# A change to a kernel

A Trainium2 kernel in raw Bass. Each change is traced through the code before it is run; then its result is given, and at the end why.

## The inputs

From the reference program:

~~~python
kernel_name = 'mk_gnn_resnorm_d1_gnn_r64_184bc8'
_drawn_inputs = setup_inputs
def setup_inputs(seed: int=0):
    np.random.seed(seed)
    _w = jnp.asarray
    def _rec_inputs():
        import jax
        import jax.numpy as jnp
        _gk = jax.random.key(seed)
        x = -0.0003713 + 1 * jax.random.normal(jax.random.fold_in(_gk, 1), (50000, 256), jnp.float32)
        src = jax.random.randint(jax.random.fold_in(_gk, 2), (25000,), 0, 50000, jnp.int32)
        dst = jnp.minimum((50000 * jax.random.uniform(jax.random.fold_in(_gk, 3), (25000,)) ** 2.0).astype(jnp.int32), 49999)
        _o = jnp.argsort(dst, stable=True)
        src = src[_o]
        dst = dst[_o]
        return (x, src, dst)
    x, src, dst = _rec_inputs()
    def _L0_gnn_setup():
        import jax, jax.numpy as jnp
        import numpy as np
        N = 50000
        E = 500000
        D = 256
        key = jax.random.key(seed)
        ks = jax.random.split(key, 12)
        s = 0.02
        x = jax.random.normal(ks[0], (N, D), dtype=jnp.float32)
        edge_index = jax.random.randint(ks[1], (2, E), 0, N, dtype=jnp.int64)
        W1 = jax.random.normal(ks[2], (D, 2 * D), dtype=jnp.float32) * s
        b1 = jax.random.normal(ks[3], (D,), dtype=jnp.float32) * s
        W2 = jax.random.normal(ks[4], (D, D), dtype=jnp.float32) * s
        b2 = jax.random.normal(ks[5], (D,), dtype=jnp.float32) * s
        w_ih = jax.random.normal(ks[6], (3 * D, D), dtype=jnp.float32) * s
        w_hh = jax.random.normal(ks[7], (3 * D, D), dtype=jnp.float32) * s
        b_ih = jax.random.normal(ks[8], (3 * D,), dtype=jnp.float32) * s
        b_hh = jax.random.normal(ks[9], (3 * D,), dtype=jnp.float32) * s
        gamma = jnp.ones((D,), dtype=jnp.float32)
        beta = jnp.zeros((D,), dtype=jnp.float32)
        return {'x': x, 'edge_index': edge_index, 'W1': W1, 'b1': b1, 'W2': W2, 'b2': b2, 'w_ih': w_ih, 'w_hh': w_hh, 'b_ih': b_ih, 'b_hh': b_hh, 'gamma': gamma, 'beta': beta}
    _L0_gnn_all = _L0_gnn_setup()
    _L0_gnn_in = {k: v for k, v in _L0_gnn_all.items() if k in ('W1', 'b1', 'W2', 'b2', 'w_ih', 'w_hh', 'b_ih', 'b_hh', 'gamma', 'beta')}
    del _L0_gnn_all
    return {'x': x, 'src': src, 'dst': dst, 'L0_gnn_W1': _L0_gnn_in['W1'], 'L0_gnn_b1': _L0_gnn_in['b1'], 'L0_gnn_W2': _L0_gnn_in['W2'], 'L0_gnn_b2': _L0_gnn_in['b2'], 'L0_gnn_w_ih': _L0_gnn_in['w_ih'], 'L0_gnn_w_hh': _L0_gnn_in['w_hh'], 'L0_gnn_b_ih': _L0_gnn_in['b_ih'], 'L0_gnn_b_hh': _L0_gnn_in['b_hh'], 'L0_gnn_gamma': _L0_gnn_in['gamma'], 'L0_gnn_beta': _L0_gnn_in['beta']}
def setup_inputs(seed=0):
    import zlib
    import numpy as np
    out = dict(_drawn_inputs(seed))
    spreads = {'L0_gnn_gamma': (1.0, 0.2), 'L0_gnn_beta': (0.0, 0.1)}
    factors = {'L0_gnn_W1': 7.12,
     'L0_gnn_b1': 8.0,
     'L0_gnn_W2': 6.92,
     'L0_gnn_b2': 8.0,
     'L0_gnn_w_ih': 6.696,
     'L0_gnn_b_ih': 5.35,
     'L0_gnn_b_hh': 8.0}
    for name, (base, spread) in spreads.items():
        noise = np.random.default_rng([zlib.crc32(name.encode()), seed]).standard_normal(out[name].shape)
        drawn = base * np.exp(spread * noise) if base else spread * noise
        out[name] = jnp.asarray(drawn.astype(out[name].dtype))
    for name, factor in factors.items():
        out[name] = (out[name] * factor).astype(out[name].dtype)
    return out
~~~

## The kernel

This version passes the check below. Parts that the changes do not touch are left out, as marked.

~~~python
from contextlib import ExitStack
import numpy as np
import concourse.bass as bass
from concourse import mybir
P = 128
D = 256
KC = D // P
G3 = 3 * D
NODES = 50000
EDGES = 25000
BLOCKS = 392
PAIRS = BLOCKS // 2
NODES_PAD = BLOCKS * P
TILES = 196
EDGES_PAD = TILES * P
QUAD = 4
SPAN = QUAD * P
LAG = 2 * QUAD
QU = 4
TURNS = PAIRS // QU
XE = 4
EU = 4
LOC = G3
HALF = G3 + 4
ROW = 2 * HALF
SLOTS = P - 2
NEVER = -32000.0
MAX_LEVELS = 200
EMPTY = float(1 << 20)
T_LOW = 8
CODE_EXP = 127 + 10 - 24
EPS_LN = 1e-5
EPS_CNT = 1e-8
C_IDENT, C_FROM, C_IOTA = 0, P, 2 * P
C_BLOCK = 3 * P
C_CODE = C_BLOCK + BLOCKS
C_PART = C_CODE + TILES
C_ROW = C_PART + 1
C_SLOT = C_ROW + TILES
C_ALL = C_SLOT + P
# ... lines 41 to 53 left out
def gnn_layer(nc, x, xt, src, dst, w1t, b1, w2, b2, wiht, whht, bih, bhh, gamma, beta, consts, out):
    f32, f32r, i32 = mybir.dt.float32, mybir.dt.float32r, mybir.dt.int32
    fp16 = mybir.dt.float16
    ACT, ALU = mybir.ActivationFunctionType, mybir.AluOpType
    ctx = ExitStack()
    with ctx:
        def sb(name, shape, dt=f32, until=ctx):
            return until.enter_context(nc.sbuf_tensor(name, shape, dt))
        def sem(name):
            return ctx.enter_context(nc.semaphore(name))
        def sems(name, n):
            return [sem(f"{name}{i}") for i in range(n)]
        messages = nc.dram_tensor("messages", [EDGES_PAD, ROW], f32, kind="Internal").ap()
        sums = [nc.dram_tensor(f"sums{h}", [PAIRS * P, ROW], f32, kind="Internal").ap() for h in range(2)]
        tile_blocks = nc.dram_tensor("tile_blocks", [TILES, P], fp16, kind="Internal").ap()
        slot_table = nc.dram_tensor("slot_table", [P * BLOCKS, 1], i32, kind="Internal").ap()
        counts = nc.dram_tensor("counts", [2, BLOCKS * P], f32, kind="Internal").ap()
# ... lines 71 to 92 left out
        before, put = sb("before", [P, ROW], f32r, until=early), sb("put", [P, ROW], f32r, until=early)
# ... lines 94 to 100 left out
        w1h, w1l = (sb(n, [P, 2 * KC, D], f32r, until=early) for n in ("w1h", "w1l"))
        xsrc, xdst = (sb(n, [P, XE, D], until=early) for n in ("xsrc", "xdst"))
        silh, sill = (sb(n, [P, 2, KC, SPAN], f32r, until=early) for n in ("silh", "sill"))
        wsh, wsl = sb("wsh", [P, KC, G3], f32r, until=early), sb("wsl", [P, KC, G3], f32r, until=early)
        b1s = sb("b1s", [P, KC], until=early)
        src_now, dst_now = sb("src_now", [P, 2, XE], i32, until=early), sb("dst_now", [P, 2, XE], i32, until=early)
        ohb, oha = sb("ohb", [P, 2, BLOCKS], fp16, until=early), sb("oha", [P, 1, P], fp16, until=early)
        ohl = sb("ohl", [P, 2, P], fp16, until=early)
        up_to_tile, later = sb("up_to_tile", [P, 2], until=early), sb("later", [P, 2], until=early)
        place_now = sb("place_now", [P, 2 * XE], i32, until=early)
        row_now = sb("row_now", [P, 2 * XE], i32, until=early)
        row_of = sb("row_of", [P, TILES], i32, until=early)
        near = sb("near", [P, 2, SPAN], fp16, until=early)
        same = sb("same", [P, P], fp16, until=early)
# ... lines 115 to 119 left out
        wih = sb("wih", [P, KC, G3], until=setup)
        parity, place, pairi, loci = (sb(n, [P, TILES], i32, until=setup) for n in ("parity", "place", "pairi", "loci"))
        blkt = sb("blkt", [P, 2, P], fp16, until=setup)
        pairf, parityf = sb("pairf", [P, TILES], until=setup), sb("parityf", [P, TILES], until=setup)
# ... lines 124 to 138 left out
        pn = [ctx.enter_context(nc.psum_tensor(f"banks{i}", [P, 2, 2, 512], f32)) for i in range(2)]
# ... lines 140 to 146 left out
        cn_ready, cn_mm, cn_cp, cn_put = sem("cn_ready"), sem("cn_mm"), sem("cn_cp"), sem("cn_put")
        idx_now = sem("idx_now")
        got_src, got_dst, e_stored = sems("got_src", XE), sems("got_dst", XE), sems("e_stored", EU)
        e_xt, e_hi, e_lo = sem("e_xt"), sem("e_hi"), sem("e_lo")
        e_hid, e_sil, e_sh, e_sl = sems("e_hid", KC), sems("e_sil", KC), sems("e_sh", KC), sems("e_sl", KC)
        e_g, e_gh, e_gl, e_loc = sems("e_g", 2), sems("e_gh", 2), sems("e_gl", 2), sem("e_loc")
        e_oh, e_cum, e_rank, e_one, e_tab = (sem(n) for n in ("e_oh", "e_cum", "e_rank", "e_one", "e_tab"))
        bt_mm, bt_cp, bt_put, e_later, e_slot = sem("bt_mm"), sem("bt_cp"), sem("bt_put"), sem("e_later"), sem("e_slot")
        got_near = sems("got_near", 2)
        e_place, placed, st_empty, st_put, st_got = sem("e_place"), sems("placed", 2 * XE), sem("st_empty"), sem("st_put"), sem("st_got")
        pool_passed, dve_passed, sp_passed = sem("pool_passed"), sem("dve_passed"), sem("sp_passed")
        tab_ready, rc_step, rc_ready = sem("tab_ready"), sem("rc_step"), sem("rc_ready")
        node_const, mg_zero = sem("node_const"), sem("mg_zero")
# ... lines 160 to 168 left out
        S = {n: sem(n) for n in names}
        def need(eng, s, value):
            if not isinstance(value, int) or value > 0:
                eng.wait_ge(s, value)
        def need_apart(eng, passed, s, value):
            need(eng, s, value)
            eng.sem_inc(passed)
        def slot(g, u):
            return g * 8 + u
        def ago(g, u, k):
            return g + (u - k) // 8, (u - k) % 8
        def quad(g, u):
            return g * 2 + u // QUAD
        def has_tile(g, u):
            return not isinstance(g, int) or 0 <= slot(g, u) < TILES
        def has_quad(g, u):
            return not isinstance(g, int) or 0 <= quad(g, u) < TILES // QUAD
        EDGE_SLOTS = TILES + LAG
        EDGE_HEAD = 12
        def edge_slots(eng, part, first=0, also=None):
            for n in range(first, EDGE_HEAD):
                part(n // 8, n % 8)
                if also is not None:
                    also(n)
            with eng.Fori(1, TILES // 8 - 1) as g:
                for v in range(8):
                    part(g + (4 + v) // 8, (4 + v) % 8)
            for n in range(TILES - 8, EDGE_SLOTS):
                part(n // 8, n % 8)
                if also is not None:
                    also(n)
        def nth(q, u):
            return (q if isinstance(q, int) else q - u) // QU + (0 if isinstance(q, int) else u // QU)
        def duo(q, u):
            return q // 2 + 1 if isinstance(q, int) else (q - u) // 2 + u // 2 + 1
        def node_turns(eng, parts, first, last):
            def step(q, u):
                for part, lag in parts:
                    if not isinstance(q, int) or 0 <= q + lag < PAIRS:
                        part(q + lag, (u + lag) % QU)
            head = QU * (-(min(lag for _, lag in parts) // QU) + 1)
            tail = PAIRS - QU * -(-max(lag for _, lag in parts) // QU)
            for q in range(first, head):
                step(q, q % QU)
            with eng.Fori(head // QU, tail // QU) as g:
                for u in range(QU):
                    step(g * QU + u, u)
            for q in range(tail, PAIRS + last):
                step(q, q % QU)
        block = ctx.enter_context(nc.Block())
        W_LOADS = 12
        N_IDX = 16
        RB_STEPS = 9
        CHUNKS = ((0, P), (P, 2 * P), (2 * P, 3 * P), (3 * P, BLOCKS))
        def store_counts(eng, c):
            b0, b1 = CHUNKS[c]
            eng.dma_start(counts[:, b0 * P:b1 * P].rearrange("r (b l) -> b r l", l=P),
                          count_rows[0:b1 - b0, c, :, :]).then_inc(cn_put, 16)
        @block.sync
        def _(sp):
            sp.dma_start(srci[:, :], src.rearrange("(p t) -> p t", p=P)).then_inc(ld_e, 16)
            sp.dma_start(dsti[:, :], dst.rearrange("(p t) -> p t", p=P)).then_inc(ld_e, 16)
            sp.dma_start(cst[:, :], consts).then_inc(ld_c, 16)
            sp.dma_start(stage[:, :, :], w1t.rearrange("(k p) n -> p k n", p=P)).then_inc(ld_w1, 16)
            row = "(a n) -> a n"
            more = [(b2s[:, k:k + 1], b2[k * P:(k + 1) * P].rearrange("(p a) -> p a", a=1)) for k in range(KC)]
            more += [(b1s[:, k:k + 1], b1[k * P:(k + 1) * P].rearrange("(p a) -> p a", a=1)) for k in range(KC)]
            more += [(w2s[:, :, :], w2.rearrange("(k p) n -> p k n", p=P)),
                    (wih[:, :, :], wiht.rearrange("(k p) n -> p k n", p=P)),
                    (whh[:, :, :], whht.rearrange("(k p) n -> p k n", p=P)),
                    (bias_gate[:, :], bih.rearrange(row, a=1).to_broadcast([P, G3])),
                    (total[:, 0, :], bhh.rearrange(row, a=1).to_broadcast([P, G3])),
                    (gammab[:, :], gamma.rearrange(row, a=1).to_broadcast([P, D])),
                    (betab[:, 0:D], beta.rearrange(row, a=1).to_broadcast([P, D])),
                    (betab[:, D:2 * D], beta.rearrange(row, a=1).to_broadcast([P, D]))]
            for a, b in more:
                sp.dma_start(a, b).then_inc(ld_w, 16)
            assert len(more) == W_LOADS
            TILES_A = P
            sp.wait_ge(st_empty, 2)
            sp.dma_start(slot_table.rearrange("(s b) a -> s (b a)", b=BLOCKS), slot_row[:, :]).then_inc(st_put, 16)
            sp.wait_ge(bt_cp, 2)
            sp.dma_start(tile_blocks[0:TILES_A, :], blkt[:, 0, :]).then_inc(bt_put, 16)
            sp.dma_start(tile_blocks[TILES_A:TILES, :], blkt[0:TILES - TILES_A, 1, :]).then_inc(bt_put, 16)
            sp.wait_ge(bt_put, 32)
            def load_near(g, u):
                if u % QUAD == 0 and has_quad(*ago(g, u, -QUAD)):
                    need_apart(sp, sp_passed, e_later, slot(g, u))
                    side = (u // QUAD + 1) % 2
                    rows = tile_blocks[bass.ds(slot(g, u) + QUAD, QUAD), :].rearrange("(a t) e -> a (t e)", a=1)
                    sp.dma_start(near[:, side, :], rows.to_broadcast([P, SPAN])).then_inc(got_near[side], 16)
            def store_messages(g, u):
                g, u = ago(g, u, LAG)
                if has_tile(g, u):
                    t = slot(g, u)
                    sp.wait_ge(e_gl[0], t + 1)
                    sp.wait_ge(e_gl[1], t + 1)
                    sp.wait_ge(e_loc, t + 1)
                    sp.dma_start(messages[bass.ds(t * P, P), :], msg[:, u % EU, :].bitcast(f32))\
                        .then_inc(e_stored[u % EU], 16)
            def edge_slot(g, u):
                load_near(g, u)
                store_messages(g, u)
            sp.dma_start(near[:, 0, :], tile_blocks[0:QUAD, :].rearrange("(a t) e -> a (t e)", a=1).to_broadcast([P, SPAN]))\
                .then_inc(got_near[0], 16)
            edge_slots(sp, edge_slot)
            sp.wait_ge(lv_ready, 1)
            n_levels = sp.value_load(levels[0:1, 0:1], min_val=1, max_val=MAX_LEVELS)
            with sp.If(n_levels > 1):
                sp.wait_ge(cn_put, 16 * len(CHUNKS))
                sp.sem_inc(v_cn)
                sp.wait_ge(v_zero, 4)
                for c in range(len(CHUNKS)):
                    store_counts(sp, c)
                with sp.Fori(0, PAIRS) as q:
                    for h in range(2):
                        sp.wait_ge(v_init, q * 2 + (h + 1))
                        sp.dma_start(sums[h][bass.ds(q * P, P), :], put[:, :].bitcast(f32)).then_inc(v_put, 16)
                        need_apart(sp, sp_passed, v_put, q * 32 + (16 * h + 16))
                sp.wait_ge(cn_put, 32 * len(CHUNKS))
                with sp.Fori(0, n_levels) as lv:
                    with sp.Fori(0, PAIRS) as q:
                        for h in range(2):
                            n = lv * BLOCKS + q * 2 + h
                            sp.dma_start(before[:, :].bitcast(f32), sums[h][bass.ds(q * P, P), :]).then_inc(v_prev, 16)
                            need_apart(sp, sp_passed, v_add, n + 1)
                            sp.dma_start(sums[h][bass.ds(q * P, P), :], put[:, :].bitcast(f32)).then_inc(v_put, 16)
                            need_apart(sp, sp_passed, v_put, n * 16 + 16 * (BLOCKS + 1))
                sp.sem_inc(v_done)
            x_pairs = x.rearrange("(r h) d -> r (h d)", h=2)
            out_pairs = out.rearrange("(r h) d -> r (h d)", h=2)
            def load_counts(q, u):
                need(sp, S["n_sg1"], q - QU + 1)
                sp.dma_start(oh[SLOTS:P, u, :, :].bitcast(f32),
                             counts[:, bass.ds(q * (2 * P), 2 * P)].rearrange("r (h l) -> r h l", h=2)).then_inc(got_c[u], 16)
            def load_x(q, u):
                need(sp, S["n_mm"], q - QU + 1)
                sp.dma_start(xts[:, u, :], xt[bass.ds(q * P, P), :]).then_inc(got_xt[u], 16)
            def load_rows(q, u):
                need(sp, S["n_diff"], q - QU + 1)
                need(sp, S["n_xb"], q - QU + 1)
                sp.dma_start(xs[:, u, :], x_pairs[bass.ds(q * P, P), :]).then_inc(got_x[u], 16)
            def store_y(q, u):
                sp.wait_ge(S["n_y"], q + 1)
                sp.dma_start(out_pairs[bass.ds(q * P, P), :], yy[:, u, :]).then_inc(n_stored[u], 16)
            sp.wait_ge(cn_put, 16 * len(CHUNKS))
            sp.wait_ge(tab_ready, 1)
            node_turns(sp, ((store_y, -7), (load_counts, 3), (load_x, 3), (load_rows, 2)), first=-3, last=7)
            for s in range(QU):
                sp.wait_ge(n_stored[s], 16 * TURNS)
        def gather(dst_tile, table, rows, done, bound=None):
            nc.gpsimd.indirect_dma_start(
                out=dst_tile, out_offset=None, in_=rows,
                in_offset=bass.IndirectOffsetOnAxis(ap=table, axis=0),
                bounds_check=bound, oob_is_err=False).then_inc(done, 16)
        @block.gpsimd
        def _(pool):
            last_row = pool.to_reg(EDGES_PAD - 1)
            last_place = pool.to_reg(SLOTS * BLOCKS - 1)
            nc.gpsimd.memset(slot_row[:, :], int(EMPTY)).then_inc(st_empty, 1)
            pool.wait_ge(ld_e, 32)
            def rows_to_place(t0, earlier, side):
                for u in range(XE):
                    need(pool, placed[side * XE + u], 16 * earlier)
                nc.gpsimd.tensor_copy(row_now[:, side * XE:side * XE + XE], row_of[:, bass.ds(t0, XE)]).then_inc(idx_now, 1)
            def place_rows(t, at):
                need_apart(pool, pool_passed, e_place, t + 1)
                nc.gpsimd.indirect_dma_start(
                    out=slot_table, out_offset=bass.IndirectOffsetOnAxis(ap=place_now[:, at:at + 1], axis=0),
                    in_=row_now[:, at:at + 1], in_offset=None,
                    bounds_check=last_place, oob_is_err=False).then_inc(placed[at], 16)
            def gather_edges(t0, turn_no, side, earlier=None):
                if earlier is not None:
                    for u in range(XE):
                        pool.wait_ge(got_dst[u], 16 * (turn_no - 1))
                    rows_to_place(t0 + (-2 * XE), earlier, side)
                nc.gpsimd.tensor_copy(src_now[:, side, :], srci[:, bass.ds(t0, XE)]).then_inc(idx_now, 1)
                nc.gpsimd.tensor_copy(dst_now[:, side, :], dsti[:, bass.ds(t0, XE)]).then_inc(idx_now, 1)
                pool.wait_ge(idx_now, 2 * turn_no + 2 if earlier is None else turn_no * 3 + 1)
                for u in range(XE):
                    need_apart(pool, pool_passed, e_xt, t0 + (u - XE + 1))
                    gather(xsrc[:, u, :], src_now[:, side, u:u + 1], x, got_src[u])
                    gather(xdst[:, u, :], dst_now[:, side, u:u + 1], x, got_dst[u])
                    if earlier is not None:
                        place_rows(t0 + (u - 2 * XE), side * XE + u)
            E_TURNS = TILES // XE
            N_PLACED = 3 * E_TURNS
            gather_edges(0, 0, 0)
            nc.gpsimd.memset(halves[:, :], -0.5).then_inc(node_const, 1)
            gather_edges(XE, 1, 1)
            pool.wait_ge(st_put, 16)
            pool.wait_ge(st_empty, 2)
            for n in range(2, 5):
                gather_edges(n * XE, n, n % 2, earlier=n // 2 - 1)
            with pool.Fori(2, E_TURNS // 2) as g:
                for side in range(2):
                    gather_edges((g * 2 + (side + 1)) * XE, g * 2 + (side + 1), (side + 1) % 2, earlier=g + (side - 1))
            for n in range(E_TURNS, E_TURNS + 2):
                rows_to_place((n - 2) * XE, n // 2 - 1, n % 2)
                pool.wait_ge(idx_now, N_PLACED + n - E_TURNS - 1)
                for u in range(XE):
                    place_rows((n - 2) * XE + u, n % 2 * XE + u)
            for at in range(2 * XE):
                pool.wait_ge(placed[at], 16 * len(range(at, TILES, 2 * XE)))
            nc.gpsimd.dma_start(slot_row[:, :], slot_table.rearrange("(s b) a -> s (b a)", b=BLOCKS)).then_inc(st_got, 16)
            pool.wait_ge(rb_ready, 2)
            for m in range(KC):
                pool.wait_ge(e_hid[m], TILES // QUAD)
                pool.wait_ge(e_sl[m], TILES // QUAD)
            for u in range(QU // 2, QU):
                for h in range(2):
                    nc.gpsimd.tensor_copy(mg[:, u, h, :], bias_rows[:, :].bitcast(f32)).then_inc(mg_zero, 1)
            pool.wait_ge(tab_ready, 1)
            pool.wait_ge(mg_zero, 2 * QU)
            for u in range(EU):
                pool.wait_ge(e_stored[u], 16 * (TILES // EU))
            def node_stage(summed):
                def copy_rows(q, u):
                    need(pool, S["n_oh"], q - QU + 2)
                    nc.gpsimd.tensor_copy(rows_now[:, 2 * u:2 * u + 4], slot_row[:, bass.ds(2 * q, 4)])\
                        .then_inc(idx_now, 1)
                    pool.wait_ge(idx_now, N_PLACED + duo(q, u))
                def gather_rows(q, u):
                    if u % 2 == 0 and not summed:
                        copy_rows(q, u)
                    for h in range(2):
                        to = mg[:, u, h, :].bitcast(f32)
                        need_apart(pool, pool_passed, S[f"n_sg{h}"], q - QU + 1)
                        if summed:
                            nc.gpsimd.dma_start(to, sums[h][bass.ds(q * P, P), :])\
                                .then_inc(got_m[2 * u + h], 16)
                        else:
                            gather(to, rows_now[:, 2 * u + h:2 * u + h + 1], messages, got_m[2 * u + h], last_row)
                def add_beta(q, u):
                    pool.wait_ge(S["n_a1"], min(q + 2, PAIRS) if isinstance(q, int) else q + 2)
                    need(pool, S["n_u"], q - QU + 1)
                    pool.wait_ge(got_x[u], 16 * (nth(q, u) + 1))
                    nc.gpsimd.tensor_tensor(out=xb[:, u, :], in0=xs[:, u, :], in1=betab[:, :], op=ALU.add)\
                        .then_inc(S["n_xb"], 1)
                def inv_std1(q, u):
                    if u % 2 == 1:
                        pool.wait_ge(S["n_v1"], duo(q, u))
                        need(pool, S["n_u"], q - QU + 1)
                        nc.gpsimd.tensor_tensor(
                            out=rs1[:, u - 1:u + 1, :].rearrange("p q h -> p (q h)"),
                            in0=ve1[:, u - 1:u + 1, :].rearrange("p q h -> p (q h)"),
                            in1=halves[:, :], op=ALU.pow).then_inc(S["n_r1"], 1)
                def inv_std2(q, u):
                    pool.wait_ge(S["n_v2"], q + 1)
                    need(pool, S["n_y"], q - QU + 1)
                    nc.gpsimd.tensor_tensor(out=rs2[:, u, :], in0=ve2[:, u, :], in1=halves[:, 0:2], op=ALU.pow)\
                        .then_inc(S["n_r2"], 1)
                node_turns(pool, ((gather_rows, 4), (inv_std1, -2), (inv_std2, -5), (add_beta, -2)), first=-4, last=5)
            pool.wait_ge(ld_w, 16 * W_LOADS)
            pool.wait_ge(lv_ready, 1)
            n_levels = pool.value_load(levels[0:1, 0:1], min_val=1, max_val=MAX_LEVELS)
            with pool.If(n_levels > 1):
                with pool.Fori(0, n_levels) as lv:
                    with pool.Fori(0, BLOCKS) as b:
                        n = lv * BLOCKS + b
                        pool.wait_ge(v_rows, lv + 1)
                        pool.wait_ge(v_sum, n + 1)
                        nc.gpsimd.tensor_copy(rows_now[:, 0:1], slot_row[:, bass.ds(b, 1)]).then_inc(v_idx, 1)
                        need_apart(pool, pool_passed, v_idx, n + 1)
                        gather(mg[:, 0, 0, :].bitcast(f32), rows_now[:, 0:1], messages, v_got, last_row)
                pool.wait_ge(v_done, 1)
                pool.wait_ge(tab_ready, 2)
                node_stage(True)
            with pool.Else():
                node_stage(False)
        @block.scalar
        def _(act):
            act.wait_ge(ld_w1, 16)
            nc.scalar.activation(w1h[:, :, :], stage[:, :, :], ACT.Copy).then_inc(w1_hi, 1)
            act.wait_ge(bt_mm, 1)
            nc.scalar.activation(blkt[:, 0, :], p_g[:, 0, 0:P], ACT.Copy).then_inc(bt_cp, 1)
            nc.scalar.activation(blkt[0:TILES - P, 1, :], p_g[0:TILES - P, 0, P:2 * P], ACT.Copy).then_inc(bt_cp, 1)
            def edge_hi(g, u):
                t, k = slot(g, u), quad(g, u)
                act.wait_ge(e_xt, t + 1)
                need(act, e_hid[1], k - 1)
                nc.scalar.activation(eh[:, u // QUAD, :, (u % QUAD) * P:(u % QUAD + 1) * P],
                                     pe_t.rearrange("p (c e) -> p c e", c=2 * KC), ACT.Copy).then_inc(e_hi, 1)
            def edge_silu(g, u):
                m = u % QUAD // 2
                g, u = ago(g, u, QUAD)
                k, side = quad(g, u), u // QUAD
                act.wait_ge(e_hid[m], k + 1)
                need(act, e_sl[m], k)
                nc.scalar.activation(sil[:, m, :], p_hid[:, m, :], ACT.Silu, bias=b1s[:, m:m + 1]).then_inc(e_sil[m], 1)
                need(act, e_g[1], k * QUAD - QUAD)
                nc.scalar.activation(silh[:, side, m, :], p_hid[:, m, :], ACT.Silu, bias=b1s[:, m:m + 1])\
                    .then_inc(e_sh[m], 1)
            def edge_message_hi(g, u, part):
                t = slot(g, u)
                n0, n1 = ((0, 2 * D), (2 * D, G3))[part]
                act.wait_ge(e_g[part], t + 1)
                need(act, e_stored[u % EU], 16 * quad(g, u))
                nc.scalar.activation(msg[:, u % EU, n0:n1], p_g[:, part, 0:n1 - n0], ACT.Copy).then_inc(e_gh[part], 1)
            def edge_slot(g, u):
                if has_tile(g, u):
                    edge_hi(g, u)
                if u % 2 == 1 and has_quad(*ago(g, u, QUAD)):
                    edge_silu(g, u)
                g, u = ago(g, u, LAG)
                if has_tile(g, u):
                    edge_message_hi(g, u, 0)
                    edge_message_hi(g, u, 1)
            for n in range(QUAD):
                edge_slot(0, n)
            act.wait_ge(ld_w, 16 * W_LOADS)
            for i in range(KC):
                act.wait_ge(wc_mm, i + 1)
                for c, (n0, n1) in enumerate(((0, 2 * D), (2 * D, G3))):
                    nc.scalar.activation(wsh[:, i, n0:n1], (p_hid, p_g)[i][:, c, 0:n1 - n0], ACT.Copy).then_inc(wc_hi, 1)
            act.wait_ge(rb_mm, 1)
            nc.scalar.activation(bias_c[:, 0:2 * D], p_hid[:, 0, :], ACT.Copy).then_inc(rb_cp, 1)
            nc.scalar.activation(bias_c[:, 2 * D:G3], p_hid[:, 1, 0:D], ACT.Copy).then_inc(rb_cp, 1)
            def tail(n):
                if n == TILES + 4:
                    act.wait_ge(rb_ready, 2)
                    for m in range(KC):
                        act.wait_ge(e_hid[m], TILES // QUAD)
                        act.wait_ge(e_sl[m], TILES // QUAD)
                if n >= TILES + 4:
                    k = n - TILES - 4
                    nc.scalar.activation(mg[:, k // 2, k % 2, :], bias_rows[:, :].bitcast(f32), ACT.Copy).then_inc(mg_zero, 1)
                if n == TILES + 5:
                    for r, bank in enumerate((p_cnt, p_tab)):
                        act.wait_ge(cn_mm, r + 1)
                        by_chunk = bank.rearrange("p (c l) -> p c l", l=P)
                        nc.scalar.activation(count_rows[:, 0:3, r, :], by_chunk[:, 0:3, :], ACT.Copy).then_inc(cn_cp, 1)
                        nc.scalar.activation(count_rows[0:BLOCKS - 3 * P, 3, r, :], by_chunk[0:BLOCKS - 3 * P, 3, :], ACT.Copy)\
                            .then_inc(cn_cp, 1)
                if n == TILES + 6:
                    act.wait_ge(cn_cp, 4)
                    for c in range(len(CHUNKS)):
                        store_counts(act, c)
            edge_slots(act, edge_slot, first=QUAD, also=tail)
            act.wait_ge(ld_c, 16)
            nc.scalar.activation(warm[:, :], ident[:, 0:1], ACT.Sigmoid)
            def gates(q, u, h):
                act.wait_ge(S[f"n_g{h}"], q + 1)
                need(act, S["n_zd"], q - 1)
                nc.scalar.activation(rz[:, u % 2, h, :], pn[u % 2][:, h, 0, :], ACT.Sigmoid).then_inc(S[f"n_rz{h}"], 1)
            def gates0(q, u):
                gates(q, u, 0)
            def gates1(q, u):
                gates(q, u, 1)
            def mean_scale(q, u):
                for h in range(2):
                    act.wait_ge(S[f"n_sg{h}"], q + 1)
                    sums_now = pn[u % 2][:, h, :, :].rearrange("p k n -> p (k n)")[:, 0:G3]
                    nc.scalar.activation(sums_now, sums_now, ACT.Copy, scale=rcount[:, bass.ds(q * 2 + h, 1)])\
                        .then_inc(S[f"n_sc{h}"], 1)
            def tanh(q, u):
                act.wait_ge(S["n_npre"], q + 1)
                need(act, S["n_xn"], q - 1)
                nc.scalar.activation(nt[:, u % 2, :], npre[:, u % 2, :], ACT.Tanh).then_inc(S["n_tanh"], 1)
            def last_norm(q, u):
                act.wait_ge(S["n_nmr"], q + 1)
                need(act, n_stored[u], 16 * nth(q, u))
                for h in range(2):
                    last = nc.scalar.activation(yy[:, u, h * D:(h + 1) * D], uu[:, u, h * D:(h + 1) * D],
                                                ACT.Identity, bias=nmr[:, u, h:h + 1], scale=rs2[:, u, h:h + 1])
                last.then_inc(S["n_y"], 1)
            def squares(q, u):
                act.wait_ge(S["n_nm2"], q + 1)
                need(act, S["n_v2"], q - QU + 1)
                need(act, n_stored[u], 16 * nth(q, u))
                for h in range(2):
                    last = nc.scalar.activation(yy[:, u, h * D:(h + 1) * D], uu[:, u, h * D:(h + 1) * D], ACT.Square,
                                                bias=nm2[:, u, h:h + 1], accum_out=sq2[:, u, h:h + 1])
                last.then_inc(S["n_sq2"], 1)
# ... lines 543 to 545 left out
        def _(dve):
# ... lines 547 to 555 left out
            nc.vector.tensor_scalar(parity[:, :], srci[:, :], 1, None, ALU.bitwise_and).then_inc(idx_ready, 1)
            nc.vector.tensor_scalar(place[:, :], srci[:, :], 1, None, ALU.arith_shift_right).then_inc(idx_ready, 1)
            nc.vector.memset(ones[:, :].bitcast(f32), 1.0).then_inc(idx_ready, 1)
            nc.vector.memset(ranks[:, :], 0.0).then_inc(idx_ready, 1)
            nc.vector.tensor_copy(row_of[:, :], cst[:, C_ROW:C_ROW + TILES]).then_inc(st_empty, 1)
            dve.wait_ge(idx_ready, 11)
            nc.vector.tensor_copy(pairf[:, :], pairi[:, :]).then_inc(idx_ready, 1)
            nc.vector.tensor_copy(parityf[:, :], parity[:, :]).then_inc(idx_ready, 1)
            nc.vector.tensor_scalar(loci[:, :], place[:, :], 127, None, ALU.bitwise_and).then_inc(idx_ready, 1)
            dve.wait_ge(idx_ready, 14)
            nc.vector.scalar_tensor_tensor(out=blkf[:, :], in0=pairf[:, :], scalar=2.0, in1=parityf[:, :],
# ... lines 567 to 572 left out
            def edge_lo(g, u):
                t, k = slot(g, u), quad(g, u)
                at = (slice(None), u // QUAD, slice(None), slice(u % QUAD * P, (u % QUAD + 1) * P))
                dve.wait_ge(e_hi, t + 1)
                need(dve, e_hid[1], k - 1)
                nc.vector.tensor_tensor(el[at], pe_t.rearrange("p (c e) -> p c e", c=2 * KC), eh[at].bitcast(f32),
                                        ALU.subtract).then_inc(e_lo, 1)
            def edge_block(g, u):
                t = slot(g, u)
                need(dve, e_tab, t - 1)
                nc.vector.tensor_scalar(ohb[:, u % 2, :], blocks[:, :], blkf[:, bass.ds(t, 1)], None, ALU.is_equal)\
                    .then_inc(e_oh, 1)
            def edge_rank(g, u):
                t = slot(g, u)
                dve.wait_ge(e_cum, t + 1)
                nc.vector.scalar_tensor_tensor(out=picked[:, :], in0=p_cum[:, 0:BLOCKS], scalar=1.0,
                                               in1=ohb[:, u % 2, :], op0=ALU.mult, op1=ALU.mult,
                                               accum_out=up_to_tile[:, u % 2:u % 2 + 1]).then_inc(e_rank, 1)
            def edge_later(g, u):
                t, side = slot(g, u), u // QUAD
                dve.wait_ge(got_near[side], 16 * (quad(g, u) // 2 + 1) if isinstance(g, int) else 16 * (g + 1))
                nc.vector.scalar_tensor_tensor(out=same[:, :], in0=near[:, side, u % QUAD * P:(u % QUAD + 1) * P],
                                               scalar=blkf[:, bass.ds(t, 1)], in1=from_here[:, :],
                                               op0=ALU.is_equal, op1=ALU.mult,
                                               accum_out=later[:, u % 2:u % 2 + 1]).then_inc(e_later, 1)
# ... lines 598 to 610 left out
            def edge_silu_lo(g, u):
                m = u % QUAD // 2
                g, u = ago(g, u, QUAD)
                k, side = quad(g, u), u // QUAD
                dve.wait_ge(e_sh[m], k + 1)
                dve.wait_ge(e_sil[m], k + 1)
                need(dve, e_g[1], k * QUAD - QUAD)
                nc.vector.tensor_tensor(sill[:, side, m, :], sil[:, m, :], silh[:, side, m, :].bitcast(f32),
                                        ALU.subtract).then_inc(e_sl[m], 1)
            def edge_message_lo(g, u, part):
                t = slot(g, u)
                n0, n1 = ((0, 2 * D), (2 * D, G3))[part]
                dve.wait_ge(e_gh[part], t + 1)
                nc.vector.tensor_tensor(msg[:, u % EU, HALF + n0:HALF + n1], p_g[:, part, 0:n1 - n0],
                                        msg[:, u % EU, n0:n1].bitcast(f32), ALU.subtract).then_inc(e_gl[part], 1)
            def edge_local(g, u):
                need(dve, e_stored[u % EU], 16 * quad(g, u))
                nc.vector.tensor_copy(msg[:, u % EU, LOC:LOC + 1], locf[:, bass.ds(slot(g, u), 1)]).then_inc(e_loc, 1)
            def edge_slot(g, u):
                here = has_tile(g, u)
                if here:
# ... lines 632 to 634 left out
                    if has_tile(*ago(g, u, -1)):
                        edge_block(*ago(g, u, -1))
                        edge_later(*ago(g, u, -1))
                if u % 2 == 1 and has_quad(*ago(g, u, QUAD)):
                    edge_silu_lo(g, u)
                g, u = ago(g, u, LAG)
# ... lines 641 to 660 left out
            def table_fields(step):
                nc.vector.tensor_scalar(slot_used[:, :], p_tab[:, 0:BLOCKS], 0.0, None, ALU.is_gt).then_inc(step, 1)
                nc.vector.tensor_scalar(empty, p_tab[:, 0:BLOCKS], 0.0, EMPTY, ALU.is_equal, ALU.mult).then_inc(step, 1)
                nc.vector.tensor_scalar(high, code, 23, None, ALU.arith_shift_right).then_inc(step, 1)
                nc.vector.tensor_scalar(low, code, 13, T_LOW - 1, ALU.arith_shift_right, ALU.bitwise_and)\
                    .then_inc(step, 1)
                nc.vector.tensor_scalar(place_, code, 16, P - 1, ALU.arith_shift_right, ALU.bitwise_and)\
                    .then_inc(step, 1)
            def table_rows(step, n, done):
                dve.wait_ge(step, n + 5)
                nc.vector.tensor_scalar(first_row, high, float(-CODE_EXP), float(T_LOW * P), ALU.add, ALU.mult)\
                    .then_inc(step, 1)
                nc.vector.scalar_tensor_tensor(out=row, in0=low, scalar=float(P), in1=place_,
                                               op0=ALU.mult, op1=ALU.add).then_inc(step, 1)
                dve.wait_ge(step, n + 7)
                nc.vector.tensor_tensor(summed, first_row, row, ALU.add).then_inc(step, 1)
                dve.wait_ge(step, n + 8)
                nc.vector.tensor_tensor(slot_row[:, :], summed, empty, ALU.add).then_inc(done, 1)
            TABLE_STEPS = 8
# ... lines 680 to 741 left out
            n_levels = dve.value_load(levels[0:1, 0:1], min_val=1, max_val=MAX_LEVELS)
            with dve.If(n_levels > 1):
                nc.vector.memset(put[:, :].bitcast(f32), 0.0).then_inc(v_zero, 1)
                dve.wait_ge(v_zero, 1)
# ... lines 746 to 765 left out
                first_sums(0, 0)
                with dve.Fori(1, BLOCKS) as b:
                    first_sums(b, b * 16)
                with dve.Fori(0, n_levels) as lv:
                    with dve.Fori(0, TILES) as t:
                        dve.wait_ge(v_tab, lv * TILES + t + 1)
                        nc.vector.tensor_scalar(ohb[:, 0, :], blocks[:, :], blkf[:, bass.ds(t, 1)], None,
# ... lines 773 to 779 left out
                    nc.vector.tensor_scalar(ranks[:, :], ranks[:, :], float(-SLOTS), None, ALU.add).then_inc(v_step, 1)
                    need_apart(dve, dve_passed, v_step, (lv + 1) * (TABLE_STEPS + 1))
                    with dve.Fori(0, BLOCKS) as b:
                        n = lv * BLOCKS + b
                        dve.wait_ge(v_got, n * 16 + 16)
# ... lines 785 to 802 left out
            def one_hot(q, u):
                for h in range(2):
                    need(dve, S[f"n_sg{h}"], q - QU + 1)
                    dve.wait_ge(got_m[2 * u + h], 16 * (nth(q, u) + 1))
                    last = nc.vector.tensor_scalar(oh[0:SLOTS, u, h, :], iota1[0:SLOTS, :],
                                                   mg[0:SLOTS, u, h, LOC:LOC + 1].bitcast(f32),
                                                   slot_used[0:SLOTS, bass.ds(q * 2 + h, 1)], ALU.is_equal, ALU.mult)
                last.then_inc(S["n_oh"], 1)
            def gated_h(q, u):
                dve.wait_ge(S["n_rz0"], q + 1)
                dve.wait_ge(S["n_rz1"], q + 1)
                dve.wait_ge(S["n_mm"], q + 1)
                nc.vector.tensor_tensor(rhn[:, u % 2, :, :], rz[:, u % 2, :, 0:D], pn[u % 2][:, :, 1, D:2 * D], ALU.mult)\
                    .then_inc(S["n_rhn"], 1)
            def n_input(q, u):
                dve.wait_ge(S["n_rhn"], q + 1)
                need(dve, S["n_tanh"], q - 1)
                nc.vector.tensor_tensor(npre[:, u % 2, :].rearrange("p (h d) -> p h d", h=2), rhn[:, u % 2, :, :],
                                        pn[u % 2][:, :, 1, 0:D], ALU.add).then_inc(S["n_npre"], 1)
            def subtract_n(q, u):
                dve.wait_ge(S["n_tanh"], q + 1)
                dve.wait_ge(got_x[u], 16 * (nth(q, u) + 1))
                nc.vector.tensor_tensor(diff[:, u % 2, :], xs[:, u, :], nt[:, u % 2, :], ALU.subtract)\
                    .then_inc(S["n_diff"], 1)
            def z_diff(q, u):
                dve.wait_ge(S["n_diff"], q + 1)
                nc.vector.tensor_tensor(zd[:, u % 2, :].rearrange("p (h d) -> p h d", h=2), rz[:, u % 2, :, D:2 * D],
                                        diff[:, u % 2, :].rearrange("p (h d) -> p h d", h=2), ALU.mult)\
                    .then_inc(S["n_zd"], 1)
            def x_new(q, u):
                dve.wait_ge(S["n_zd"], q + 1)
                nc.vector.tensor_tensor(xn[:, u, :], zd[:, u % 2, :], nt[:, u % 2, :], ALU.add).then_inc(S["n_xn"], 1)
            def scale_gamma(q, u):
                dve.wait_ge(S["n_a1"], q + 1)
                for h in range(2):
                    last = nc.vector.scalar_tensor_tensor(
                        out=tg[:, u % 2, h * D:(h + 1) * D], in0=xn[:, u, h * D:(h + 1) * D],
                        scalar=ag1[:, u, h, 0:1], in1=gammab[:, :], op0=ALU.subtract, op1=ALU.mult)
                last.then_inc(S["n_tg"], 1)
# ... lines 842 to 852 left out
            def minus_mean(q, u):
                dve.wait_ge(S["n_u"], q + 1)
                need(dve, S["n_nmr"], q - QU + 1)
                nc.vector.tensor_scalar(nm2[:, u, :], usum[:, u, :], -1.0 / D, None, ALU.mult).then_inc(S["n_nm2"], 1)
            def var_eps2(q, u):
                dve.wait_ge(S["n_sq2"], q + 1)
                need(dve, S["n_r2"], q - QU + 1)
                nc.vector.tensor_scalar(ve2[:, u, :], sq2[:, u, :], 1.0 / D, EPS_LN, ALU.mult, ALU.add)\
                    .then_inc(S["n_v2"], 1)
            def shift(q, u):
                dve.wait_ge(S["n_r2"], q + 1)
                need(dve, S["n_y"], q - QU + 1)
                nc.vector.tensor_tensor(nmr[:, u, :], nm2[:, u, :], rs2[:, u, :], ALU.mult).then_inc(S["n_nmr"], 1)
            def stats1(q, u):
                dve.wait_ge(S["n_xn"], q + 1)
                for h in range(2):
                    last = nc.vector.bn_stats(st1[:, u, h, :], xn[:, u, h * D:(h + 1) * D])
                last.then_inc(S["n_s1"], 1)
            def aggregate1(q, u):
                need_apart(dve, dve_passed, S["n_s1"], q + 1)
                for h in range(2):
                    last = nc.vector.bn_aggr(ag1[:, u, h, :], st1[:, u, h, :])
                last.then_inc(S["n_a1"], 1)
            def var_eps1(q, u):
                if u % 2 == 1:
                    dve.wait_ge(S["n_a1"], q + 1)
                    nc.vector.tensor_scalar(ve1[:, u - 1:u + 1, :], ag1[:, u - 1:u + 1, :, 1], EPS_LN, None, ALU.add)\
                        .then_inc(S["n_v1"], 1)
# ... lines 881 to 884 left out
        def _(pe):
            def mm(out_, lhsT, rhs, start, stop, skip=False):
                return nc.tensor.matmul(out_, lhsT, rhs, start=start, stop=stop, skip_group_check=skip)
# ... lines 888 to 891 left out
            def edge_transpose(g, u):
                t, nth_ = slot(g, u), quad(g, u) + 1
                pe.wait_ge(got_src[u % XE], 16 * nth_)
                pe.wait_ge(got_dst[u % XE], 16 * nth_)
                need(pe, e_lo, t)
                for c in range(2 * KC):
                    tile = (xsrc if c < KC else xdst)[:, u % XE, (c % KC) * P:(c % KC + 1) * P]
                    last = nc.tensor.transpose(pe_t[:, c * P:(c + 1) * P], tile, ident)
                last.then_inc(e_xt, 1)
            def edge_counted(g, u, first=False):
                pe.wait_ge(e_oh, slot(g, u) + 1)
                need(pe, e_rank, slot(g, u))
                mm(p_cum[:, 0:BLOCKS], every[:, :], ohb[:, u % 2, :], first, True, True).then_inc(e_cum, 1)
            def edge_table(g, u, first=False):
                t = slot(g, u)
                pe.wait_ge(e_one, t + 1)
                mm(p_cnt[:, 0:BLOCKS], ohl[:, u % 2, :], ohb[:, u % 2, :], first, True, True).then_inc(e_tab, 1)
            def edge_hidden(g, u):
                m, c0 = u % QUAD // 2, u % 2 * KC
                g, u = ago(g, u, QUAD)
                k, side = quad(g, u), u // QUAD
                if c0 == 0:
                    pe.wait_ge(e_lo, k * QUAD + QUAD)
                    need(pe, e_sh[m], k)
                o = p_hid[:, m, :]
                for c in range(c0, c0 + KC):
                    wh, wl = (w[:, c, m * P:(m + 1) * P] for w in (w1h, w1l))
                    mm(o, wh, eh[:, side, c, :], c == 0, False, True)
                    mm(o, wh, el[:, side, c, :], False, False, True)
                    last = mm(o, wl, eh[:, side, c, :], False, c == 2 * KC - 1, True)
                if c0 == KC:
                    last.then_inc(e_hid[m], 1)
            def edge_project(g, u):
                t, side, e0 = slot(g, u), u // QUAD, u % QUAD * P
                if u % QUAD == 0:
                    for m in range(KC):
                        pe.wait_ge(e_sl[m], quad(g, u) + 1)
                for part, (n0, n1) in enumerate(((0, 2 * D), (2 * D, G3))):
                    need(pe, e_gl[part], t)
                    o = p_g[:, part, 0:n1 - n0]
                    for m in range(KC):
                        h, l = (s[:, side, m, e0:e0 + P] for s in (silh, sill))
                        mm(o, h, wsh[:, m, n0:n1], m == 0, False, True)
                        mm(o, h, wsl[:, m, n0:n1], False, False, True)
                        last = mm(o, l, wsh[:, m, n0:n1], False, m == KC - 1, True)
                    last.then_inc(e_g[part], 1)
            def edge_slot(g, u):
                head = isinstance(g, int) and g == 0
                if has_tile(*ago(g, u, 1)):
                    edge_table(*ago(g, u, 1), first=head and u == 1)
                if has_tile(g, u):
                    edge_counted(g, u, first=head and u == 0)
                    edge_transpose(g, u)
                if has_quad(*ago(g, u, QUAD)):
                    edge_hidden(g, u)
                if has_tile(*ago(g, u, LAG)):
                    edge_project(*ago(g, u, LAG))
# ... lines 949 to 967 left out
            def tail(n):
                if n == TILES + 3:
                    pe.wait_ge(lv_top, 1)
                    mm(p_cum[0:1, 0:P], top[:, :], ident, True, True).then_inc(lv_row, 1)
                if n == TILES + 4:
                    pe.wait_ge(cn_ready, 2)
                    for of, bank in ((edges_of, p_cnt), (at_least_1, p_tab)):
                        for c, (b0, b1) in enumerate(CHUNKS):
                            last = nc.tensor.transpose(bank[0:b1 - b0, c * P:(c + 1) * P], of[:, b0:b1], ident)
                        last.then_inc(cn_mm, 1)
            edge_slots(pe, edge_slot, first=QUAD, also=tail)
            pe.wait_ge(rb_ready, 2)
            def segment_products(h, set_, one_hots, rows):
                for part, (n0, n1) in enumerate(((0, 2 * D), (2 * D, G3))):
                    o = set_[:, h, part, 0:n1 - n0]
                    mm(o, one_hots, rows[:, n0:n1], True, False, True)
                    last = mm(o, one_hots, rows[:, HALF + n0:HALF + n1], False, True, True)
                return last
            pe.wait_ge(lv_ready, 1)
# ... lines 987 to 990 left out
            n_levels = pe.value_load(levels[0:1, 0:1], min_val=1, max_val=MAX_LEVELS)
            with pe.If(n_levels > 1):
                pe.sem_inc(v_tab)
                pe.sem_inc(v_sum)
                with pe.Fori(0, n_levels) as lv:
                    def level_tile(t, first):
                        pe.wait_ge(v_oh, (lv * TILES + t) * 2 + 2)
                        mm(p_tab[:, 0:BLOCKS], oha[:, 0, :], ohb[:, 0, :], first, True, True).then_inc(v_tab, 1)
                    level_tile(0, True)
                    with pe.Fori(1, TILES) as t:
                        level_tile(t, False)
                    with pe.Fori(0, BLOCKS) as b:
                        pe.wait_ge(v_one, lv * BLOCKS + b + 1)
                        segment_products(0, pn[1], oh[:, 0, 0, :], mg[:, 0, 0, :]).then_inc(v_sum, 1)
            def segment_sum(q, u):
                pe.wait_ge(S["n_oh"], q + 1)
                pe.wait_ge(got_c[u], 16 * (nth(q, u) + 1))
                need(pe, S["n_npre"], q - 1)
                for h in range(2):
                    segment_products(h, pn[u % 2], oh[:, u, h, :], mg[:, u, h, :]).then_inc(S[f"n_sg{h}"], 1)
            def node_products(q, u, h):
# ... lines 1012 to 1014 left out
                for c in range(KC):
                    last = mm(o[:, h, 0, :], xts[:, u, (2 * h + c) * P:(2 * h + c + 1) * P], whh[:, c, 0:2 * D],
                              False, c == KC - 1, True)
                last.then_inc(S[f"n_g{h}"], 1)
                mm(o[:, h, 1, D:2 * D], ones[:, :], bias_hn[:, :], False, False, True)
                for c in range(KC):
                    last = mm(o[:, h, 1, D:2 * D], xts[:, u, (2 * h + c) * P:(2 * h + c + 1) * P], whh[:, c, 2 * D:G3],
                              False, c == KC - 1, True)
                return last
            def products0(q, u):
                node_products(q, u, 0)
            def products1(q, u):
                node_products(q, u, 1).then_inc(S["n_mm"], 1)
            node_turns(pe, ((products0, 0), (segment_sum, 1), (products1, 0)), first=-1, last=0)
def kernel(x, src, dst, L0_gnn_W1, L0_gnn_b1, L0_gnn_W2, L0_gnn_b2, L0_gnn_w_ih, L0_gnn_w_hh,
           L0_gnn_b_ih, L0_gnn_b_hh, L0_gnn_gamma, L0_gnn_beta):
    import concourse.bacc as bacc
    from concourse.bass_utils import run_bass_kernel_spmd
    def arr(a):
        return np.ascontiguousarray(np.asarray(a))
# ... lines 1035 to 1049 left out
    for name, a in ins.items():
        arrays[f"in_{name}"] = a
        args.append(nc.dram_tensor(f"in_{name}", a.shape, mybir.dt.from_np(a.dtype), kind="ExternalInput").ap())
    args.append(nc.dram_tensor("out_y", (NODES_PAD, D), mybir.dt.float32, kind="ExternalOutput").ap())
# ... lines 1054 to 1057 left out
~~~

## The check

Each version is built for the chip and then run in the instruction-level simulator with its race detector on. The run must end, and the outputs must be finite and agree with the reference within bounds. A version can fail by a data race, a semaphore race, a deadlock, NaN or inf, wrong values, a read of memory that it has not written, or a refusal by the build. The simulator fills memory that was never written with NaN and refuses most reads of bytes that still belong to an earlier tile.

## Change 1, to the kernel above

~~~diff
--- before.py
+++ after.py
@@ -337,37 +337,51 @@
                     out=slot_table, out_offset=bass.IndirectOffsetOnAxis(ap=place_now[:, at:at + 1], axis=0),
                     in_=row_now[:, at:at + 1], in_offset=None,
                     bounds_check=last_place, oob_is_err=False).then_inc(placed[at], 16)
-            def gather_edges(t0, turn_no, side, earlier=None):
+            def indices(t0, turn_no, side, earlier=None):
                 if earlier is not None:
                     for u in range(XE):
                         pool.wait_ge(got_dst[u], 16 * (turn_no - 1))
                     rows_to_place(t0 + (-2 * XE), earlier, side)
                 nc.gpsimd.tensor_copy(src_now[:, side, :], srci[:, bass.ds(t0, XE)]).then_inc(idx_now, 1)
                 nc.gpsimd.tensor_copy(dst_now[:, side, :], dsti[:, bass.ds(t0, XE)]).then_inc(idx_now, 1)
-                pool.wait_ge(idx_now, 2 * turn_no + 2 if earlier is None else turn_no * 3 + 1)
+            def gather_edges(t0, turn_no, side, then, place=True):
+                pool.wait_ge(idx_now, turn_no * 3 + 1 if place else 2 * turn_no + 2)
                 for u in range(XE):
                     need_apart(pool, pool_passed, e_xt, t0 + (u - XE + 1))
                     gather(xsrc[:, u, :], src_now[:, side, u:u + 1], x, got_src[u])
                     gather(xdst[:, u, :], dst_now[:, side, u:u + 1], x, got_dst[u])
-                    if earlier is not None:
+                    if u == XE - 1:
+                        then()
+                    if place:
                         place_rows(t0 + (u - 2 * XE), side * XE + u)
             E_TURNS = TILES // XE
             N_PLACED = 3 * E_TURNS
-            gather_edges(0, 0, 0)
+            def turn(n):
+                def then():
+                    if n + 1 < E_TURNS:
+                        indices((n + 1) * XE, n + 1, (n + 1) % 2, None if n < 1 else (n + 1) // 2 - 1)
+                    else:
+                        rows_to_place((n - 1) * XE, (n + 1) // 2 - 1, (n + 1) % 2)
+                gather_edges(n * XE, n, n % 2, then, place=n >= 2)
+            indices(0, 0, 0)
+            turn(0)
             nc.gpsimd.memset(halves[:, :], -0.5).then_inc(node_const, 1)
-            gather_edges(XE, 1, 1)
             pool.wait_ge(st_put, 16)
-            pool.wait_ge(st_empty, 2)
-            for n in range(2, 5):
-                gather_edges(n * XE, n, n % 2, earlier=n // 2 - 1)
-            with pool.Fori(2, E_TURNS // 2) as g:
+            for n in range(1, 5):
+                turn(n)
+            with pool.Fori(2, E_TURNS // 2 - 1) as g:
                 for side in range(2):
-                    gather_edges((g * 2 + (side + 1)) * XE, g * 2 + (side + 1), (side + 1) % 2, earlier=g + (side - 1))
+                    def then():
+                        indices((g * 2 + (side + 2)) * XE, g * 2 + (side + 2), side, g)
+                    gather_edges((g * 2 + (side + 1)) * XE, g * 2 + (side + 1), (side + 1) % 2, then)
+            for n in range(E_TURNS - 2, E_TURNS):
+                turn(n)
             for n in range(E_TURNS, E_TURNS + 2):
-                rows_to_place((n - 2) * XE, n // 2 - 1, n % 2)
                 pool.wait_ge(idx_now, N_PLACED + n - E_TURNS - 1)
                 for u in range(XE):
                     place_rows((n - 2) * XE + u, n % 2 * XE + u)
+                    if n == E_TURNS and u == 0:
+                        rows_to_place((n - 1) * XE, (n + 1) // 2 - 1, (n + 1) % 2)
             for at in range(2 * XE):
                 pool.wait_ge(placed[at], 16 * len(range(at, TILES, 2 * XE)))
             nc.gpsimd.dma_start(slot_row[:, :], slot_table.rearrange("(s b) a -> s (b a)", b=BLOCKS)).then_inc(st_got, 16)
~~~

### Trace

1. The hunk, part by part.
 - `gather_edges` is split. `indices(t0, turn_no, side, earlier)` holds the `got_dst` and `placed` waits and the writes of `row_now`, `src_now` and `dst_now`, each incrementing `idx_now`. The new `gather_edges` holds the `idx_now` wait, the gathers and `place_rows`.
 - `then()` runs after the gathers of u = 3 and before `place_rows` of u = 3. It prepares the next turn's indices.
 - `turn(n)` wraps this. `indices(0, 0, 0)` starts it off, and the `halves` memset still follows turn 0 only.
 - `pool.wait_ge(st_put, 16)` moves before turn 1, and `pool.wait_ge(st_empty, 2)` is removed.
 - The static head becomes turns 1 to 4, the loop becomes `Fori(2, E_TURNS // 2 - 1)`, and a static tail `range(E_TURNS - 2, E_TURNS)` is added.
 - In the final placing loop, `rows_to_place` moves into turn 48's `then` and after u = 0 of n = 49.

2. Turn coverage. `TILES` = 196 and `XE` = 4, so `E_TURNS` = 49. Static turns are 0, then 1..4. The loop has g = 2..22 and turn number `g * 2 + (side + 1)`: g = 2 gives 5 and 6, g = 12 gives 25 and 26, g = 22 gives 45 and 46. The tail gives 47 and 48. All 49 turns occur once, in order.

3. Loop indices. In the loop the next turn is 2g+2+side. Its side is (2g+2+side) % 2 = side, which is what is passed. Its `earlier` by the static formula is (2g+2+side)//2 - 1 = g for side 0 and for side 1, as passed. Turn 4 (static) prepares turn 5 with 5//2 - 1 = 1 on side 1. The loop prepares turn 6 with g = 2 and turn 47 (g = 22, side 1) with 22; 47//2 - 1 = 22. The largest loop t0 is 47*4 = 188, so `bass.ds(188, 4)` ends at 191, inside 196. `then` closes over `side` and `g` but is called before the iteration ends, so late binding does no harm.

4. `idx_now` counts. `indices(0, 0, 0)` gives 2, and turn 0 waits 2*0+2 = 2. Turn 0's `then` passes None (n < 1), so the count is 4, and turn 1 waits 2*1+2 = 4 with `place=False`. Turn 1's `then` passes `earlier` = 0, which is not None, so three copies give 7; turn 2 waits 3*2+1 = 7. Turn 26 waits 79 = 4 + 3*25. Turn 48 waits 145, supplied in turn 47. Turn 48's `then` adds one: 146. The loop n = 49 waits 147 + 49 - 49 - 1 = 146, then adds one after u = 0: 147, and n = 50 waits 147. The total `N_PLACED` = 147 that `copy_rows` builds on is unchanged. At every wait the threshold equals all increments issued so far, so no later copy can stand in for an earlier one.

5. Does the removed `st_empty` wait leave `row_of` unordered? `row_of` is written by VectorE with `.then_inc(st_empty, 1)`; Pool's `memset(slot_row)` gives the other 1. Its first Pool read is in `rows_to_place(0, 0, 0)`, in turn 1's `then`. Before turn 1 stands `pool.wait_ge(st_put, 16)`. That count comes from the SP store of `slot_row`, issued after `sp.wait_ge(st_empty, 2)`, and 2 needs both increments. The chain VectorE copy, `st_empty`, SP DMA, `st_put`, Pool orders the read. The initial fill of `slot_table` is also landed before the first `place_rows` in turn 2.

6. Can the earlier `st_put` wait hang? Turn 1's gathers now stand behind it. `st_put` needs the Pool memset, issued first in the stream, and the VectorE copy of `row_of`, which precedes VectorE's edge slots. The printed SP lines before that store are loads and the one wait. Nothing printed there needs turn 1's gathers; some VectorE setup lines are left out, and the verdict does not rest on them.

7. Is `src_now`/`dst_now` overwritten while a gather still reads it? Turn n+1's copies now happen in turn n after its last gathers, and write side (n+1)%2, last read by turn n-1. Turn 1's `then` (turn 2, side 0) waits `got_dst[u]` >= 16*(2-1) = 16, so turn 0's dst gathers have landed. For src, turn 1 at u = 3 has waited `e_xt` >= 4+0 = 4, and PE's `edge_transpose` waits `got_src` and `got_dst` before that increment. At turn 26: `got_dst` >= 16*26 covers turns 0..25, and `e_xt` >= 104 covers tiles up to 103, which is turn 25's last. Turn n's gathers read the other side. Ordered.

8. Could `got_dst[u]` >= 16n be met by a mix of turn n-1's and turn n's increments, since turn n's gather is already in flight? The Trainium skill's DMA page warns that two DMAs in flight on one semaphore can fill each other's count. Here turn n's gather into slot u is issued only after `need_apart(pool, pool_passed, e_xt, t0 + (u - XE + 1))`, i.e. tile 4(n-1)+u transposed, which PE does only after `got_dst[u]` reached 16n. So the two are not in flight together, and the count already stands at 16n when the later one is issued.

9. `row_now` and `placed`. Turn n+1's `row_now` half is side (n+1)%2; the outstanding `place_rows` of turn n, u = 3, reads side n%2. So moving `then()` in front of that call disturbs no byte. The half being written was last read by turn n-1's placements, awaited with 16*`earlier`: turn 4's rows wait 16*1 on `placed[0..3]`, raised in turn 2; turn 48's rows wait 16*23 (turns 2..46, 23 uses). In turn 48's `then`, `rows_to_place(188, 23, 1)` waits on turns 3..47, 23 uses. After u = 0 of n = 49, `rows_to_place(192, 24, 0)` waits on turns 2..48, 24 uses, all issued by then. Every `placed` target counts only DMAs already issued, so no cycle forms, and each is exactly the full count.

10. Other circular waits: can holding `place_rows(u = 3)` behind `then()` stall? The waits in `then()` are `got_dst`, already met by step 8, and `placed` of turn n-1, whose DMAs are issued. VectorE's lines that write `place_now` are left out; the order of placements by tile is unchanged, so any wait there on `placed` sees the same sequence. `place_rows` keeps its `e_place` >= t+1 wait. The gathers of a turn still wait on `e_xt` of the turn before.

11. Builder matters. The new symbolic values are `g` as `earlier` (used as `16 * earlier`) and `(g * 2 + (side + 2)) * XE`, the same kind of expression as `g + (side - 1)` and the earlier t0. Operands, engines and shapes are the same Pool copies and indirect DMAs, with no new buffer. `pool_passed` is incremented as many times as before: per turn four, plus four per placing turn.

12. The `halves` memset and the final `placed` totals (16 per use) keep their readers' conditions: tile 192+u still goes on `placed[u]`, 188+u on `placed[4+u]`.

13. Weighing. No fault stands. The riskiest access is Pool's first read of `row_of` without its direct `st_empty` wait; it is closed by `sp.wait_ge(st_empty, 2)` ahead of the DMA that raises `st_put`. Next is the early overwrite of `src_now`, closed by the `e_xt` wait at u = 3. The forecast is that the version runs through with the same values. The remaining doubt lies in left-out lines that might depend on Pool's order.

Verdict before the run: it passes the check (chance of passing: 90 in 100).

### Result

The version passed the check. It also gave the right result on a Trainium2 chip.

## Why change 1 passed

A near version failed with a data race:

~~~text
RaceCondition: Single-core race (core 0)
WRITE(xsrc) without proper synchronization with prior op WRITE(xsrc) that updates got_src0 to 16, but this WRITE only waited on got_src0 >= 0. Both are SDMA packets (numbered per (queue, engine) ring, over the whole run, in the order their producers registered them): prior is packets on SWDGE queue 0 (qPoolDynamic) engines 0,1,2,3,4,5,6,7,8,9,10,11,12,13,14,15 (#0 on engine 0); current is packets on SWDGE queue 0 (qPoolDynamic) engines 0,1,2,3,4,5,6,7,8,9,10,11,12,13,14,15 (#8 on engine 0): same ring (engine 0), but no packet from #0 up to (not including) #8 carries DMB or WB, and a bit on the [cut]
[cut]
~~~

From that version to this one:

~~~diff
--- before.py
+++ after.py
@@ -355,8 +355,4 @@
                     if place:
                         place_rows(t0 + (u - 2 * XE), side * XE + u)
-                for u in range(XE):
-                    need_apart(pool, pool_passed, e_xt, t0 + (u - XE + 1))
-                    gather(xsrc[:, u, :], src_now[:, side, u:u + 1], x, got_src[u])
-                    gather(xdst[:, u, :], dst_now[:, side, u:u + 1], x, got_dst[u])
             E_TURNS = TILES // XE
             N_PLACED = 3 * E_TURNS
@@ -371,12 +367,11 @@
             turn(0)
             nc.gpsimd.memset(halves[:, :], -0.5).then_inc(node_const, 1)
-            turn(1)
             pool.wait_ge(st_put, 16)
-            for n in range(2, 5):
+            for n in range(1, 5):
                 turn(n)
             with pool.Fori(2, E_TURNS // 2 - 1) as g:
                 for side in range(2):
                     def then():
-                        indices((g * 2 + (side + 2)) * XE, g * 2 + (side + 2), side, g + side)
+                        indices((g * 2 + (side + 2)) * XE, g * 2 + (side + 2), side, g)
                     gather_edges((g * 2 + (side + 1)) * XE, g * 2 + (side + 1), (side + 1) % 2, then)
             for n in range(E_TURNS - 2, E_TURNS):
~~~

The place most easily broken is the reuse of `src_now` and `dst_now`. The next turn's indices are now copied while the current turn's gathers may still be in flight. Turn n's gathers read side n%2 and `then()` writes side (n+1)%2. By then u = 3 has waited on `e_xt` for all of turn n-1's tiles, and PE raises `e_xt` only after its `got_src` and `got_dst` waits. The same line, `need_apart(pool, pool_passed, e_xt, t0 + (u - XE + 1))`, guards `xsrc` and `xdst`: a buffer is refilled only after its previous tile was transposed.

That guard holds for one gather per buffer per turn. The near version issued the gathers a second time in `gather_edges`, with the same thresholds. In turn 0 they are -3, -2, -1 and 0, so `need` emits no wait. In turn 1 they are 1 to 4, already met by the first loop. Nothing therefore separated the two fills of one `xsrc` slot. The message names two WRITEs of `xsrc`: the prior one takes `got_src0` to 16, the current one waited only on 0, which fits turn 0, u = 0. The Trainium skill's DMA page agrees that one queue does not order two DMAs; only the full completion count does. Removing the second loop leaves one fill per guard.

The trace in hindsight. The forecast was right. Steps 7 and 8 decided it: they show that `e_xt` orders both the index halves and the in-flight gathers on one semaphore, and the second of these is the ordering whose absence the near version's message reports, there for `xsrc` and `got_src0`. Recounted: `idx_now` 79 at turn 26, 145 at turn 48, 146 and 147 in the placing loop; `placed` multiples 23, 23 and 24; all agree with the code. Step 6 touched left-out VectorE setup and step 10 left-out writers of `place_now`. The pass settles both doubts for this version: no hang and no race appeared.

To carry over. When indirect gathers are regrouped into turns, check that each refill of a buffer has its own threshold counting the release of the previous fill; a repeated wait on a value already met orders nothing new, and sharing a DMA queue does not order two fills of one buffer either.
